# A change to a kernel

A Trainium2 kernel in raw Bass. Each change is traced through the code before it is run; then its result is given, and at the end why.

## The inputs

From the reference program:

~~~python
kernel_name = 'mk_conv_attn_hybrid_d2_conv_nchw256_r2_5ba38e'
~~~

The reference program's inputs, by name, type and shape:

~~~text
x: float32 [2, 128, 32, 32]
L0_conv_wq: float32 [128, 128]
L0_conv_bq: float32 [128]
L0_conv_wk: float32 [128, 128]
L0_conv_bk: float32 [128]
L0_conv_wv: float32 [128, 128]
L0_conv_bv: float32 [128]
L0_conv_gamma: float32 [128]
L0_conv_beta: float32 [128]
L1_attn_Wqkv: float32 [128, 3072]
L1_attn_bqkv: float32 [3072]
L1_attn_W0: float32 [1024, 128]
L1_attn_b0: float32 [128]
L1_ffn_Wr: float32 [128, 8]
L1_ffn_br: float32 [8]
L1_ffn_W1: float32 [8, 128, 256]
L1_ffn_b1: float32 [8, 256]
L1_ffn_W2: float32 [8, 256, 128]
L1_ffn_b2: float32 [8, 128]
L1_ffn_gamma: float32 [128]
L1_ffn_beta: float32 [128]
~~~

## The kernel

This version passes the check below. Parts that the changes do not touch are left out, as marked.

~~~python
from contextlib import ExitStack
import concourse.bass as bass
from concourse import mybir
F32 = mybir.dt.float32
BF16 = mybir.dt.bfloat16
F32R = mybir.dt.float32r
U32 = mybir.dt.uint32
ALU = mybir.AluOpType
ACT = mybir.ActivationFunctionType
AX_X = mybir.AxisListType.X
P = 128
NEG = -1.0e30
BIG = 3.0e38
BAND_KEYS = 362
def build(nc, t):
    x_in, out = t["x"], t["out"]
    B, C, H, W = x_in.shape
    HW = H * W
    N = B * HW
    assert C == P and W == 32 and B == 2
    GN_SIZE = C // 32
    BAND = BAND_KEYS
    KEYS = 3 * P
    BLOCKS = HW // P
    RUN = 16
    LINES = HW // RUN
    SHEARED = HW + RUN * RUN
    BUFS = 4
    D = C
    HEADS = t["L1_attn_Wqkv"].shape[1] // (3 * D)
    GROUP_AT = [0]
    for r in range(3):
        GROUP_AT.append(GROUP_AT[-1] + (HW - r + 2) // 3)
    SCORE_SCALE = float(D) ** -0.5
    TILES = HW // P
    PER_IMAGE = TILES
    E = t["L1_ffn_Wr"].shape[1]
    FF = t["L1_ffn_W1"].shape[2]
    FC = FF // P
    TOPK = 2
    CAPACITY = float(-(-N * 1.25 // E))
    def segments(section, image):
        first_row = (2 * section + image) * HW
        pieces = []
        for r in range(3):
            lo, hi = GROUP_AT[r], GROUP_AT[r + 1]
            cuts = [lo] + [c for c in (512,) if lo < c < hi] + [hi]
            for a, b in zip(cuts, cuts[1:]):
                pieces.append((a, b - a, (first_row + r) % 3, (first_row + r) // 3 + a - lo))
        return pieces
    def groups(section, image):
        first_row = (2 * section + image) * HW
        return [(GROUP_AT[r], GROUP_AT[r + 1], (first_row + r) % 3, (first_row + r) // 3) for r in range(3)]
    ctx = ExitStack()
    with ctx:
        def sb(name, shape, dt=F32):
            return ctx.enter_context(nc.sbuf_tensor(name, shape, dt))
        def sem(name):
            return ctx.enter_context(nc.semaphore(name))
        ps = ctx.enter_context(nc.psum_tensor("ps", [P, 8 * 512], F32))
        def bank(n, lo=0, hi=512, rows=P):
            return ps[0:rows, n * 512 + lo:n * 512 + hi]
        def slot(n, lo=0, hi=1024):
            return ps[:, n * 1024 + lo:n * 1024 + hi]
# ... lines 65 to 75 left out
        NVEC = 8
        NROWS = NVEC + E * FC + E
        NCOLS = NROWS + 3 * HEADS
        cols = sb("cols", [P, NCOLS])
        VEC = {n: cols[:, i:i + 1] for i, n in enumerate(
# ... lines 81 to 86 left out
        bqkv_q = sb("bqkv_q", [P, 3, HEADS])
        w0 = sb("w0", [P, HEADS, D])
        w1 = sb("w1", [P, E, FF])
        w2 = sb("w2", [P, E, FC, D])
# ... lines 91 to 95 left out
        with ExitStack() as conv_only:
            conv_k_hi, conv_k_lo = (
                conv_only.enter_context(nc.sbuf_tensor(n, [P, 2, HW], F32R)) for n in ("conv_k_hi", "conv_k_lo"))
# ... lines 99 to 105 left out
        ROWS = N // P
# ... lines 107 to 113 left out
        with ExitStack() as early:
            probs = early.enter_context(nc.sbuf_tensor("probs", [P, BUFS, KEYS], F32))
            probsT = early.enter_context(nc.sbuf_tensor("probsT", [P, BUFS, KEYS], F32))
            conv_q_hi = early.enter_context(nc.sbuf_tensor("conv_q_hi", [P, N], F32R))
            conv_q_lo = early.enter_context(nc.sbuf_tensor("conv_q_lo", [P, N], F32R))
        with ExitStack() as middle:
            kT_hi, kT_lo, qT_hi, qT_lo = (
                middle.enter_context(nc.sbuf_tensor(n, [P, 2, HW], F32R)) for n in ("kT_hi", "kT_lo", "qT_hi", "qT_lo"))
        with ExitStack() as values_phase:
            t1, _, xs = (values_phase.enter_context(nc.sbuf_tensor(n, shape, F32)) for n, shape in (
# ... lines 124 to 134 left out
        with ExitStack() as key_input:
            xk = key_input.enter_context(nc.sbuf_tensor("xk", [P, 2, HW], F32))
        fold = sb("fold", [P, HEADS, 3, D])
        with ExitStack() as conv_mask:
            band = conv_mask.enter_context(nc.sbuf_tensor("band_sb", [P, PER_IMAGE, BAND], BF16))
# ... lines 140 to 158 left out
        FOLD_BANKS = 3 * HEADS // 4
        FOLD_AT = (5, 7, 6, 5, 7, 6)
        def wvT(n):
            place = xv[:, :, :].rearrange("p b n -> p (b n)") if n < 4 else \
                vtok[:, :, :, :].rearrange("p b n c -> p (b n c)")[:, 0:N]
            return place[:, n % 4 * 512:(n % 4 + 1) * 512]
        def wvT_block(n):
            return wvT(n // 4)[:, n % 4 * D:(n % 4 + 1) * D]
# ... lines 167 to 178 left out
        x_in_sem = sem("x_landed")
        mask_in = sem("mask_landed")
        conv_w_in, cols_in, wqkv_in, w0_in, ffn_in = (sem(n) for n in (
            "conv_w_landed", "cols_landed", "wqkv_landed", "w0_landed", "ffn_landed"))
        out_sem = sem("out_stored")
# ... lines 184 to 187 left out
        ws_ready = [sem(f"ws_ready{b}") for b in range(2)]
        cb_ps, cb_sb = (sem(n) for n in ("cb_ps", "cb_sb"))
        k_ps, k_sb, k_lo_sb, q_ps, q_sb, q_lo_sb, v_ps, v_sb = (sem(n) for n in (
            "k_ps", "k_sb", "k_lo_sb", "q_ps", "q_sb", "q_lo_sb", "v_ps", "v_sb"))
# ... lines 192 to 199 left out
        def ln_sems(k):
            return {n: sem(f"ln{k}_{n}") for n in (
                "mean", "centred", "square", "var", "sqrt", "rstd", "spread", "out")}
        LN = [ln_sems(k) for k in range(3)]
# ... lines 204 to 220 left out
        LN_PARTS = [((0, 1, 2, 3),), ((0, 1, 2, 3),), ((0, 1, 2), (3,))]
        CONV_TILES = N // P
        LAG_T, LAG_V = 2, 3
        CONV_STEPS = CONV_TILES + LAG_V
        CHUNKS = HW // 512
        def score_bank(n):
            return n % 3
        def out_bank(n):
            return 3 + n % 3
        def conv_at(step, lag):
            return step - lag if 0 <= step - lag < CONV_TILES else None
        def of_chunk(c):
            return c // CHUNKS, c % CHUNKS * 512
        def shift_at(b, j):
            return bank((j - 1) % 3, 0, 1) if b == 0 else bank(4, j, j + 1)
        FIRST_JOBS = (("k", 0), ("q", 0), ("k", 1))
        STEP_JOB = {0: ("v", 0), 1: ("q", 1), 2: ("v", 1), 4: ("k", 2), 5: ("q", 2), 6: ("k", 3), 7: ("v", 2),
                    9: ("q", 3), 10: ("v", 3)}
        STEP_OF = {job: s for s, job in STEP_JOB.items()}
        JOB_BANK = dict(zip(FIRST_JOBS, (6, 7, 5))) | {job: 6 + n % 2 for n, job in enumerate(STEP_JOB.values())}
        PREVIOUS_IN_BANK = dict(zip(STEP_JOB.values(), FIRST_JOBS[:2] + tuple(STEP_JOB.values())))
        def sheared(b, i):
            start = conv_e[:, b, i * P:i * P + P]
            return bass.AP(tensor=start.tensor, offset=start.offset,
                           ap=[list(start.ap[0]), [RUN, P // RUN], [RUN + 1, RUN]])
        THIRDS = ((0, 22, 0), (22, 43, 2), (43, 64, 1))
        def in_loop(eng, first, end, body, *tail):
            for i in range(first):
                body(i)
            with eng.Fori(first, end) as i:
                body(i)
            for i in tail:
                body(i)
        def at_head(h):
            return slice(h, h + 1) if isinstance(h, int) else bass.ds(h, 1)
        def head_jobs(last, keys_at, queries_at):
            jobs = []
            for b in range(2):
                name, image = (("", 1), ("next ", 0))[b]
                for n in range(TILES):
                    for kind, at in (("keys", keys_at), ("queries", queries_at)):
                        if n == at and not (b and last):
                            jobs.append((name + kind, image, 0))
                    jobs.append(("score", b, n))
            return jobs
        def tensor_jobs(last):
            return head_jobs(last, 1, 1)
        def scalar_jobs(last):
            return head_jobs(last, 0, 1)
        def vector_jobs(last):
            return head_jobs(last, 1, 1)
        PRE = 2
        PER_HEAD = 2 * TILES + 4
        SLOTS = 4
        block = ctx.enter_context(nc.Block())
        @block.sync
        def _(sp):
            for b in range(2):
                sp.dma_start(xq[:, b * HW:(b + 1) * HW], t["x_queries"][:, b, :]).then_inc(xq_in[b], 16)
                sp.dma_start(xk[:, b, :], t["x_keys"][:, b, :]).then_inc(xk_in[b], 16)
            sp.wait_ge(xq_in[1], 16)
            sp.dma_start(wqkv[:, :, :, :],
                         t["L1_attn_Wqkv"].rearrange("c (j d h) -> c j d h", j=3, h=HEADS)).then_inc(wqkv_in, 16)
            sp.dma_start(x[:, :].rearrange("p (b n) -> p b n", b=2), x_in.rearrange("b c h w -> c b (h w)"))\
                .then_inc(x_in_sem, 16)
            sp.dma_start(w1[:, :, :], t["L1_ffn_W1"].rearrange("e c f -> c e f")).then_inc(ffn_in, 16)
            sp.dma_start(w2[:, :, :, :],
                         t["L1_ffn_W2"].rearrange("e (g f) c -> f e g c", f=P)).then_inc(ffn_in, 16)
            sp.dma_start(wr[:, :], t["L1_ffn_Wr"]).then_inc(ffn_in, 16)
            sp.dma_start(br[:, :], t["L1_ffn_br"].rearrange("(a e) -> a e", a=1)).then_inc(ffn_in, 16)
            of = out.rearrange("b c h w -> c b (h w)")
            for n in range(4):
                sp.wait_ge(out_ready, n + 1)
                b, half = n // 2, n % 2
                sp.dma_start(of[:, b, half * 512:(half + 1) * 512],
                             conv_o[:, n * 512:(n + 1) * 512]).then_inc(out_sem, 16)
            sp.wait_ge(out_sem, 64)
        @block.gpsimd
        def _(pool):
            g = nc.gpsimd
            count = [0]
            def step(inst):
                inst.then_inc(pool_step, 1)
                count[0] += 1
                pool.wait_ge(pool_step, count[0])
            g.memset(norm_eps[:, :], 1e-5).then_inc(norm_consts, 1)
            step(g.memset(ident[:, :], 0.0))
            g.affine_select(out=ident[:, :], in_=ident[:, :], compare_op=ALU.not_equal, fill=1.0, base=0,
                            pattern=[[-1, P]], channel_multiplier=1).then_inc(ident_made, 1)
            pool.wait_ge(ident_made, 1)
            g.tensor_copy(ident_b[:, :], ident[:, :]).then_inc(consts, 1)
            g.memset(ones[:, :], 1.0).then_inc(consts, 1)
            g.memset(mean_w[:, :], 1.0 / C).then_inc(consts, 1)
            gv = group_w[:, :].rearrange("p (g k) -> p g k", k=GN_SIZE)
            step(g.memset(group_w[:, :], 1.0 / GN_SIZE))
            step(g.affine_select(out=gv, in_=gv, compare_op=ALU.is_ge, fill=0.0, base=0,
                                 pattern=[[-GN_SIZE, C // GN_SIZE], [0, GN_SIZE]], channel_multiplier=1))
            step(g.affine_select(out=gv, in_=gv, compare_op=ALU.is_ge, fill=0.0, base=GN_SIZE - 1,
                                 pattern=[[GN_SIZE, C // GN_SIZE], [0, GN_SIZE]], channel_multiplier=-1))
            g.tensor_tensor(apart_w[:, :], ident[:, :], group_w[:, :], ALU.subtract).then_inc(consts, 1)
            step(g.memset(mean_window[:, :], 0.0))
            g.memset(mean_window[:, ROWS - 1:ROWS], 1.0 / C).then_inc(norm_consts, 1)
            step(g.memset(row_sel[:, :, :], 0.0))
            g.affine_select(out=row_sel[:, :, :], in_=row_sel[:, :, :], compare_op=ALU.not_equal, fill=1.0,
                            base=0, pattern=[[-1, ROWS], [0, P]], channel_multiplier=1).then_inc(norm_consts, 1)
            step(g.memset(head_sel[:, :, :], 0.0))
            for part in range(3):
                inst = g.affine_select(out=head_sel[:, :, :], in_=head_sel[:, :, :], compare_op=ALU.not_equal,
                                       fill=1.0, base=-part * HEADS, pattern=[[-1, HEADS], [0, P]],
                                       channel_multiplier=1)
                if part < 2:
                    step(inst)
# ... lines 333 to 346 left out
            def stage(h):
                src = wqkv[:, :, :, at_head(h)].rearrange("p j d o -> p j (d o)")
                g.tensor_copy(w_head[:, 0, :, :], src).then_inc(staged, 1)
                g.tensor_tensor(w_head[:, 1, :, :], src, score_scale[:, 0:1].broadcast_to([P, 3 * D])
                                .rearrange("p (j d) -> p j d", j=3), ALU.mult).then_inc(staged, 1)
# ... lines 352 to 359 left out
            def queries_remainder(b, count):
                pool.wait_ge(q_full, count * 3 + 3)
                g.tensor_tensor(qT_lo[:, b, :], queries_full, qT_hi[:, b, :].bitcast(F32), ALU.subtract)\
                    .then_inc(q_split, 1)
# ... lines 364 to 367 left out
                    if b == 0:
                        queries_remainder(1, h * 2 + 1)
                        if last:
                            for image in range(2):
                                for lo, hi, _, tok in groups(2, image):
                                    g.tensor_copy(xv[:, image, lo:hi], xn[:, tok:tok + hi - lo])\
                                        .then_inc(xv_ready, 1)
                        else:
                            pool.wait_ge(job_ps, PRE + h * PER_HEAD + tensor_jobs(False).index(("queries", 1, 0)) + 1)
                            stage(h + 1)
                    elif not last:
                        queries_remainder(0, h * 2 + 2)
                    pool.wait_ge(tile_maxed, h * (4 * TILES) + (b + 1) * 2 * TILES)
                    g.tensor_copy(diag_all[:, bass.ds(h * (2 * TILES) + b * TILES, TILES)], diag8[:, b, :])\
                        .then_inc(diag_saved, 1)
            in_loop(pool, 1, HEADS - 1, head, HEADS - 1)
            def stage_values(h2):
                for p in range(2):
                    if not (isinstance(h2, int) and h2 == 0):
                        pool.wait_ge(xs_used[1], h2 * 2 + p - 1)
                    pair = h2 * 2 + p
                    g.tensor_copy(sel_h[:, p, :], head_sel[:, at_head(pair), :].rearrange("p o m -> p (o m)"))\
                        .then_inc(v_staged[p], 1)
                    g.tensor_copy(fold_h[:, p, :, :], fold[:, at_head(pair), :, :]
                                  .rearrange("p o j d -> p (o j) d")).then_inc(v_staged[p], 1)
            in_loop(pool, 1, HEADS // 2, stage_values)
            for c in range(4):
                pool.wait_ge(xn_hi_ready, c + 1)
                at = slice(c * 512, (c + 1) * 512)
                g.tensor_tensor(xn_lo[:, at], xn[:, at], xn_hi[:, at].bitcast(F32), ALU.subtract)\
                    .then_inc(xn_lo_ready, 1)
            pool.wait_ge(idx_ready, 2)
            pool.wait_ge(xs_used[1], HEADS)
            for b in range(2):
                for k in range(TOPK):
                    n = b * TOPK + k
                    e = pool.value_load(top_i[0:1, b, k:k + 1], min_val=0, max_val=E - 1)
                    chosen = w1[:, bass.ds(e, 1), :].rearrange("p o f -> p (o f)")
                    g.tensor_copy(w1_hi[:, b, k, :], chosen).then_inc(w1_ready, 1)
                    pool.wait_ge(w1_ready, 2 * n + 1)
                    g.tensor_tensor(w1_lo[:, b, k, :], chosen, w1_hi[:, b, k, :].bitcast(F32), ALU.subtract)\
                        .then_inc(w1_ready, 1)
        @block.scalar
        def _(act):
            a = nc.scalar
            act.dma_start(conv_wT[:, :, :], t["conv_wT"]).then_inc(conv_w_in, 16)
            act.dma_start(cols[:, :], t["columns"]).then_inc(cols_in, 16)
            act.dma_start(band[:, :, :], t["band"]).then_inc(mask_in, 16)
            act.wait_ge(mask_in, 16)
            act.dma_start(w0[:, :, :], t["L1_attn_W0"].rearrange("(d h) c -> d h c", h=HEADS)).then_inc(w0_in, 16)
            probes = [0]
            def load_table(function):
                n = probes[0]
                probes[0] += 1
                a.activation(table_probe[:, n:n + 1], ones[:, 0:1], function)
            act.wait_ge(consts, 2)
            load_table(ACT.Sqrt)
            def group_root(b):
                act.wait_ge(gn_apart, b + 1)
                a.activation(st[:, 16 + b:17 + b], bank(5 - 2 * b, 1, 2), ACT.Square).then_inc(gn_square, 1)
                act.wait_ge(gn_var, b + 1)
                a.activation(st[:, 20 + b:21 + b], bank(3 + b, 2, 3), ACT.Sqrt, bias=norm_eps[:, :])\
                    .then_inc(gn_root, 1)
            act.wait_ge(norm_consts, 1)
            group_root(0)
            group_root(1)
            load_table(ACT.Exp)
            def take_keys(c):
                b, lo = of_chunk(c)
                act.wait_ge(k_ps, c + 1)
                a.activation(conv_k_hi[:, b, lo:lo + 512], bank(JOB_BANK["k", c]), ACT.Identity,
                             bias=conv_b[:, 1, b:b + 1]).then_inc(k_sb, 1)
            def take_queries(c):
                act.wait_ge(q_ps, c + 1)
                a.activation(conv_q_hi[:, c * 512:(c + 1) * 512], bank(JOB_BANK["q", c]), ACT.Identity,
                             bias=conv_b[:, 0, c // 2:c // 2 + 1]).then_inc(q_sb, 1)
            def take_job(kind, c):
                if kind == "k":
                    take_keys(c)
                elif kind == "q":
                    take_queries(c)
            act.wait_ge(cb_sb, 3)
            for kind, c in FIRST_JOBS:
                take_job(kind, c)
            for s in range(CONV_STEPS):
                n = conv_at(s, LAG_T)
                if n is not None:
                    act.wait_ge(ct_ps, n + 1)
                    a.copy(probsT[:, n % BUFS, :], bank(out_bank(n), 0, KEYS)).then_inc(ct_sb, 1)
                n = conv_at(s, 0)
                if n is not None:
                    act.wait_ge(cm_sb, n + 1)
                    a.activation(probs[:, n % BUFS, 0:BAND], probs[:, n % BUFS, 0:BAND], ACT.Exp,
                                 bias=negmax[:, n % BUFS:n % BUFS + 1], scale=-1.0,
                                 accum_out=psums[:, n % BUFS:n % BUFS + 1]).then_inc(ce_sb, 1)
                n = conv_at(s, LAG_V)
                if n is not None:
                    b, i = n // PER_IMAGE, n % PER_IMAGE
                    act.wait_ge(co_ps, n + 1)
                    if n == 0:
                        act.wait_ge(zeroed, 2)
                    a.activation(sheared(b, i), bank(out_bank(n), KEYS, 512).rearrange("p (j r) -> p j r", r=RUN),
                                 ACT.Identity, bias=conv_b[:, 2, b:b + 1]).then_inc(cx_sb, 1)
                if s in STEP_JOB:
                    if STEP_JOB[s] == ("k", CHUNKS):
                        act.wait_ge(cb_sb, 6)
                    take_job(*STEP_JOB[s])
            load_table(ACT.Sqrt)
            def take_transposed(first, end):
                for n in range(first, end):
                    act.wait_ge(f_T_ps, n + 1)
                    a.copy(wvT(n), bank(n)).then_inc(f_T_sb, 1)
            def take_folded(first, end):
                for n in range(first, end):
                    act.wait_ge(f_m_ps, n + 1)
                    a.copy(fold_flat[:, n * 512:(n + 1) * 512], bank(FOLD_AT[n])).then_inc(f_m_sb, 1)
            take_transposed(0, 2)
            act.wait_ge(bn_eps, 1)
            a.activation(st[:, 26:27], st[:, 26:27], ACT.Sqrt).then_inc(bn_root, 1)
            take_transposed(2, 4)
            act.wait_ge(bn_aff, 1)
            act.wait_ge(folded, 2)
            for b in range(2):
                for lo, hi, _ in THIRDS:
                    a.activation(conv_e[:, b, lo * RUN:hi * RUN], conv_e[:, b, lo * RUN:hi * RUN], ACT.Relu,
                                 scale=st[:, 30:31], bias=st[:, 31:32]).then_inc(bn_relu, 1)
            take_transposed(4, FOLD_BANKS)
            def squares_of(k):
                for c in range(4):
                    act.wait_ge(LN[k]["centred"], c + 1)
                    a.activation(squares[:, c * 512:(c + 1) * 512], centred[:, c * 512:(c + 1) * 512],
                                 ACT.Square).then_inc(LN[k]["square"], 1)
            def root(k, n, var_bank):
                act.wait_ge(LN[k]["var"], n + 1)
                a.activation(rstd[:, n, :], bank(var_bank, 0, P, rows=ROWS), ACT.Sqrt, bias=norm_eps[0:ROWS, :])\
                    .then_inc(LN[k]["sqrt"], 1)
            squares_of(0)
            take_folded(0, 2)
            act.wait_ge(norm_consts, 3)
            root(0, 0, 4)
            load_table(ACT.Exp)
            take_folded(2, FOLD_BANKS)
            act.wait_ge(bq_ready, 1)
            def evacuate(kind, b, h, s, count):
                section = 1 if "keys" in kind else 0
                dst, bias = (kT_hi, bqkv) if section else (qT_hi, bqkv_q)
                if section == 0 and not (isinstance(count, int) and count == 0):
                    act.wait_ge(q_split, count)
                for lo, hi, j, _ in groups(section, b):
                    a.activation(dst[:, b, lo:hi], slot(s, lo, hi), ACT.Identity, bias=bias[:, j, at_head(h)])\
                        .then_inc(hi_ready, 1)
                if section == 0:
                    for lo, hi, j, _ in groups(section, b):
                        a.activation(queries_full[:, lo:hi], slot(s, lo, hi), ACT.Identity,
                                     bias=bias[:, j, at_head(h)]).then_inc(q_full, 1)
# ... lines 523 to 525 left out
            def head(h):
                last = isinstance(h, int) and h == HEADS - 1
                scores = 0
                for kind, b, tile in scalar_jobs(last):
                    n = tensor_jobs(last).index((kind, b, tile))
                    s = (PRE + n) % SLOTS
                    if kind == "score":
# ... lines 533 to 536 left out
                        if not (isinstance(h, int) and h == 0 and scores <= 2):
                            act.wait_ge(exp_done, h * (2 * TILES) + scores - 2)
                        a.activation(exps[:, scores % 2, :], slot(s), ACT.Exp, bias=nmax_all[:, at],
                                     accum_out=sum_all[:, at]).then_inc(exp_done, 1)
                    else:
# ... lines 542 to 544 left out
            act.wait_ge(a_sum, 1)
            a.activation(a_all[:, :], a_rest[:, :], ACT.Exp).then_inc(a_exp, 1)
            for b in range(2):
                act.wait_ge(aT_ps, b + 1)
                a.copy(aT[:, b, :], bank(6 + b, rows=9 * HEADS).bitcast(BF16)[:, 0:HW]).then_inc(aT_sb, 1)
            load_table(ACT.Sqrt)
            squares_of(1)
            root(1, 0, 0)
            load_table(ACT.Exp)
            act.wait_ge(t1_ready, 6)
            a.activation(x1[:, :], t1[:, :], ACT.Identity, bias=VEC["L1_ffn_beta"]).then_inc(t1_beta, 1)
# ... lines 556 to 558 left out
            for n, (src, e_at, col) in enumerate((
                    (bank(2, 0, 2 * E).rearrange("p (b e) -> p b e", b=2), 2, 0), (rt[:, 5, :, :], 6, 3))):
                act.wait_ge(r_in, n + 1)
                for b in range(2):
                    a.activation(rt[:, e_at, b, :], src[:, b, :], ACT.Exp, bias=rs_[:, col, b:b + 1],
                                 accum_out=rs_[:, col + 1, b:b + 1]).then_inc(r_exp, 1)
            act.wait_ge(r_in, 3)
            a.activation(rs_[:, 8, :], rs_[:, 7, :], ACT.Exp).then_inc(r_exp, 1)
            load_table(ACT.Gelu)
            def gelu(n):
                b, k = n // 4, n % 2
# ... lines 570 to 581 left out
            def square(c):
                act.wait_ge(LN[2]["centred"], c + 1)
                a.activation(squares[:, c * 512:(c + 1) * 512], centred[:, c * 512:(c + 1) * 512],
                             ACT.Square).then_inc(LN[2]["square"], 1)
            for n in range(8):
                gelu(n)
                if n in (5, 7):
                    square((n - 5) // 2)
            load_table(ACT.Sqrt)
            square(2)
            root(2, 0, 0)
            square(3)
            root(2, 1, 6)
        @block.tensor
        def _(pe):
            mm = nc.tensor.matmul
            pe.wait_ge(ident_made, 1)
            pe.wait_ge(consts, 4)
            def group_apart(b):
                pe.wait_ge(gn_stats, b + 1)
                mm(bank(5 - 2 * b, 1, 2), apart_w[:, :], st[:, 4 + 2 * b:5 + 2 * b], start=True, stop=True)
                mm(bank(5 - 2 * b, 0, 1), group_w[:, :], st[:, 4 + 2 * b:5 + 2 * b], start=True, stop=True)
                mm(bank(3 + b, 2, 3), group_w[:, :], st[:, 5 + 2 * b:6 + 2 * b], start=True, stop=False)\
                    .then_inc(gn_apart, 1)
            def group_variance(b):
                pe.wait_ge(gn_square, b + 1)
                mm(bank(3 + b, 2, 3), group_w[:, :], st[:, 16 + b:17 + b], start=False, stop=True)\
                    .then_inc(gn_var, 1)
            def mean_shift(b, j):
                mm(shift_at(b, j), conv_ws[:, b, j, :], st[:, 18 + b:19 + b],
                   start=True, stop=True).then_inc(cb_ps, 1)
            group_apart(0)
            group_variance(0)
            pe.wait_ge(conv_w_in, 16)
            def project_job(kind, c):
                to = JOB_BANK[kind, c]
                if kind == "v":
                    b, lo = of_chunk(c)
                    for k in range(4):
                        last = mm(bank(to, k * P, (k + 1) * P), xk[:, b, lo + k * P:lo + (k + 1) * P],
                                  conv_ws[:, b, 2, :], start=True, stop=True)
                    last.then_inc(v_ps, 1)
                elif kind == "k":
                    b, lo = of_chunk(c)
                    mm(bank(to), conv_ws[:, b, 1, :], xk[:, b, lo:lo + 512], start=True, stop=True)\
                        .then_inc(k_ps, 1)
                else:
                    mm(bank(to), conv_ws[:, c // 2, 0, :], xq[:, c * 512:(c + 1) * 512], start=True, stop=True)\
                        .then_inc(q_ps, 1)
            def taken(kind, c):
                pe.wait_ge({"k": k_lo_sb, "q": q_lo_sb, "v": v_sb}[kind], c + 1)
            pe.wait_ge(ws_ready[0], 1)
            mean_shift(0, 1)
            pe.wait_ge(xk_in[0], 16)
            project_job("k", 0)
            pe.wait_ge(ws_ready[0], 2)
            mean_shift(0, 0)
            project_job("q", 0)
            project_job("k", 1)
            pe.wait_ge(ws_ready[0], 3)
            mean_shift(0, 2)
            group_apart(1)
            group_variance(1)
            def step_job(s):
                if s not in STEP_JOB:
                    return
                taken(*PREVIOUS_IN_BANK[STEP_JOB[s]])
                if STEP_JOB[s] == ("k", CHUNKS):
                    pe.wait_ge(ws_ready[1], 2)
                    pe.wait_ge(xk_in[1], 16)
                    pe.wait_ge(xq_in[1], 16)
                project_job(*STEP_JOB[s])
            pe.wait_ge(mask_in, 16)
            pe.wait_ge(zeroed, 1)
            for s in range(CONV_STEPS):
                n = conv_at(s, 0)
                if n is not None:
                    b, i = n // PER_IMAGE, n % PER_IMAGE
                    taken("k", CHUNKS * b + min((i * P + BAND - 1) // 512, CHUNKS - 1))
                    taken("q", CHUNKS * b + i // 4)
                    if n >= 3:
                        pe.wait_ge(cm_sb, n - 2)
                    q_at = slice(n * P, (n + 1) * P)
                    first, split = i * P, min(BAND, HW - i * P)
                    mm(bank(score_bank(n), 0, BAND), ident_b[:, :], band[:, i, :], start=True, stop=False,
                       skip_group_check=True)
                    for queries, keys in ((conv_q_hi, conv_k_hi), (conv_q_hi, conv_k_lo), (conv_q_lo, conv_k_hi)):
                        for lo, hi, key in ((0, split, first), (split, BAND, 0)):
                            if lo < hi:
                                last = mm(bank(score_bank(n), lo, hi), queries[:, q_at],
                                          keys[:, b, key:key + hi - lo], start=False,
                                          stop=queries is conv_q_lo, skip_group_check=True)
                    last.then_inc(cs_ps, 1)
                n = conv_at(s, LAG_T)
                if n is not None:
                    if n >= 3:
                        pe.wait_ge(cx_sb, n - 2)
                    if n == 0:
                        pe.wait_ge(cb_sb, 3)
                    if n == 1:
                        pe.wait_ge(cb_sb, 6)
                    if n == 2:
                        taken("k", 1)
                    pe.wait_ge(cn_sb, n + 1)
                    for k in range(3):
                        last = nc.tensor.transpose(bank(out_bank(n), k * P, (k + 1) * P),
                                                   probs[:, n % BUFS, k * P:(k + 1) * P], ident[:, :])
                    last.then_inc(ct_ps, 1)
                n = conv_at(s, LAG_V)
                if n is not None:
                    b, i = n // PER_IMAGE, n % PER_IMAGE
                    taken("v", CHUNKS * b + min((i + 2) // 4, CHUNKS - 1))
                    pe.wait_ge(ct_sb, n + 1)
                    for k in range(3):
                        last = mm(bank(out_bank(n), KEYS, 512), vtok[:, b, (i + k) % BLOCKS, :],
                                  probsT[:, n % BUFS, k * P:(k + 1) * P], start=(k == 0), stop=(k == 2))
                    last.then_inc(co_ps, 1)
                step_job(s)
                if s == 0:
                    pe.wait_ge(ws_ready[1], 2)
                    for j in (1, 0, 2):
                        mean_shift(1, j)
            pe.wait_ge(wqkv_in, 16)
            pe.wait_ge(cx_sb, N // P)
            for n in range(3 * HEADS):
                last = nc.tensor.transpose(bank(n // 4, n % 4 * D, (n % 4 + 1) * D), wqkv[:, n % 3, :, n // 3],
                                           ident[:, :])
                if n % 4 == 3:
                    last.then_inc(f_T_ps, 1)
            pe.wait_ge(w0_in, 16)
            for h in range(HEADS):
                last = mm(bank(6, 3 * h, 3 * h + 3), w0[:, h, :], bqkv[:, :, h], start=True, stop=True)
            last.then_inc(vb_ps, 1)
            def fold_products(n):
                if n == 2:
                    pe.wait_ge(vb_sb, 1)
                elif n > 2:
                    pe.wait_ge(f_m_sb, n - 2)
                for m in range(4 * n, 4 * n + 4):
                    last = mm(bank(FOLD_AT[n], m % 4 * D, (m % 4 + 1) * D), wvT_block(m), w0[:, m // 3, :],
                              start=True, stop=True)
                last.then_inc(f_m_ps, 1)
            def channel_means(k, c, source, name, n):
                mm(bank(n), mean_w[:, :], source[:, c * 512:(c + 1) * 512], start=True, stop=True)\
                    .then_inc(LN[k][name], 1)
            def variances(k, part, n, c):
                chunks = LN_PARTS[k][part]
                pe.wait_ge(LN[k]["square"], c + 1)
                for i in range(4 * c, 4 * c + 4):
                    last = mm(bank(n, 0, P, rows=ROWS), mean_window[:, ROWS - 1 - i:2 * ROWS - 1 - i],
                              squares[:, i * P:(i + 1) * P], start=i == 4 * chunks[0],
                              stop=i == 4 * chunks[-1] + 3)
                if c == chunks[-1]:
                    last.then_inc(LN[k]["var"], 1)
            def spread(k, c, n):
                part = [c in chunks for chunks in LN_PARTS[k]].index(True)
                pe.wait_ge(LN[k]["rstd"], part + 1)
                for i in range(4 * c, 4 * c + 4):
                    last = mm(bank(n, i % 4 * P, (i % 4 + 1) * P), row_sel[:, i, :], rstd[:, part, :],
                              start=True, stop=True)
                last.then_inc(LN[k]["spread"], 1)
# ... lines 743 to 766 left out
            def project(kind, b, s):
                section = 1 if "keys" in kind else 0
                for at, n, j, tok in segments(section, b):
                    last = mm(slot(s, at, at + n), w_head[:, 1 - section, j, :], xn[:, tok:tok + n], start=True, stop=True)
                last.then_inc(job_ps, 1)
# ... lines 772 to 826 left out
            def broadcast(h, p, b):
                if not (isinstance(h, int) and h == 0):
                    pe.wait_ge(xs_sb[b], h)
                for half in range(2):
                    last = mm(slot(2 + b, half * 512, (half + 1) * 512), sel_h[:, p, :],
                              aT[:, b, half * 512:(half + 1) * 512], start=True, stop=True)
                last.then_inc(ab_ps[b], 1)
            def value_products(h, p, b):
                pe.wait_ge(xs_sb[b], h + 1)
                for at, n, j, _ in segments(2, b):
                    last = mm(slot(b, at, at + n), fold_h[:, p, j, :], xs[:, b, at:at + n],
                              start=False, stop=False, skip_group_check=True)
                last.then_inc(xs_used[b], 1)
            def values(h2):
                for p in range(2):
                    h = h2 * 2 + p
                    pe.wait_ge(v_staged[p], h2 * 2 + 2)
                    broadcast(h, p, 0)
                    if not (isinstance(h, int) and h == 0):
                        value_products(h - 1, 1 - p, 1)
                    broadcast(h, p, 1)
                    value_products(h, p, 0)
# ... lines 849 to 894 left out
            def last_means(c):
                pe.wait_ge(u_ready, c + 1)
                if c >= 2:
                    pe.wait_ge(LN[2]["centred"], c - 1)
                channel_means(2, c, tokens_out, "mean", 6 + c % 2)
# ... lines 900 to 908 left out
                    variances(2, 0, 0, 0)
                    variances(2, 0, 0, 1)
            variances(2, 0, 0, 2)
            last_means(3)
            for c in range(3):
                spread(2, c, 1 + c)
            pe.wait_ge(u_ready, 4)
            variances(2, 1, 6, 3)
            spread(2, 3, 4)
        @block.vector
        def _(dve):
            v = nc.vector
            count = [0]
            def step(inst):
                inst.then_inc(dve_step, 1)
                count[0] += 1
                dve.wait_ge(dve_step, count[0])
            def image_stats(b):
                dve.wait_ge(xq_in[b], 16)
                for half in range(2):
                    at = b * HW + half * 512
                    v.bn_stats(bn6[:, 2 * b + half, :], xq[:, at:at + 512]).then_inc(dve_step, 1)
                count[0] += 2
                dve.wait_ge(dve_step, count[0])
                v.bn_aggr(st[:, 4 + 2 * b:6 + 2 * b], bn6[:, 2 * b:2 * b + 2, :]).then_inc(gn_stats, 1)
            def image_rstd(b):
                dve.wait_ge(gn_var, b + 1)
                v.tensor_copy(st[:, 18 + b:19 + b], bank(5 - 2 * b, 0, 1)).then_inc(gn_rstd, 1)
                dve.wait_ge(gn_root, b + 1)
                v.reciprocal(st[:, 22 + b:23 + b], st[:, 20 + b:21 + b]).then_inc(gn_rstd, 1)
            def shift_bias(b, j):
                dve.wait_ge(cb_ps, (1, 0, 2).index(j) + 1 if b == 0 else 6)
                if j == 0:
                    inst = v.tensor_scalar(conv_b[:, 0, b:b + 1], shift_at(b, 0), VEC["L0_conv_bq"], -1.0,
                                           ALU.add, ALU.mult)
                else:
                    inst = v.tensor_scalar(conv_b[:, j, b:b + 1], shift_at(b, j), -1.0,
                                           VEC[("L0_conv_bq", "L0_conv_bk", "L0_conv_bv")[j]], ALU.mult, ALU.add)
                inst.then_inc(cb_sb, 1)
            image_stats(0)
            image_rstd(0)
            dve.wait_ge(gn_rstd, 2)
            dve.wait_ge(conv_w_in, 16)
            for j, sign in ((1, 1.0), (0, -1.0), (2, 1.0)):
                v.tensor_scalar(conv_ws[:, 0, j, :], conv_wT[:, j, :], st[:, 22:23], sign, ALU.mult, ALU.mult)\
                    .then_inc(ws_ready[0], 1)
            dve.wait_ge(cols_in, 16)
            shift_bias(0, 1)
            shift_bias(0, 0)
            image_stats(1)
            shift_bias(0, 2)
            image_rstd(1)
            dve.wait_ge(cb_sb, 3)
            def keys_lo(c):
                b, lo = of_chunk(c)
                dve.wait_ge(k_sb, c + 1)
                at = slice(lo, lo + 512)
                v.scalar_tensor_tensor(conv_k_lo[:, b, at], bank(JOB_BANK["k", c]),
                                       conv_b[:, 1, b:b + 1], conv_k_hi[:, b, at].bitcast(F32),
                                       ALU.add, ALU.subtract).then_inc(k_lo_sb, 1)
            def queries_lo(c):
                dve.wait_ge(q_sb, c + 1)
                at = slice(c * 512, (c + 1) * 512)
                v.scalar_tensor_tensor(conv_q_lo[:, at], bank(JOB_BANK["q", c]), conv_b[:, 0, c // 2:c // 2 + 1],
                                       conv_q_hi[:, at].bitcast(F32), ALU.add, ALU.subtract).then_inc(q_lo_sb, 1)
            def values_of(c):
                b, lo = c // CHUNKS, c % CHUNKS * 4
                dve.wait_ge(v_ps, c + 1)
                v.tensor_copy(vtok[:, b, lo:lo + 4, :].rearrange("p n c -> p (n c)"), bank(JOB_BANK["v", c]))\
                    .then_inc(v_sb, 1)
            take_job = {"k": keys_lo, "q": queries_lo, "v": values_of}
            stats = [0]
            def channel_stats(b, lo, hi, tiles):
                dve.wait_ge(cx_sb, tiles)
                v.bn_stats(bn6[:, stats[0], :], conv_e[:, b, lo:hi]).then_inc(dve_step, 1)
                stats[0] += 1
                count[0] += 1
            def fold_sheared(b):
                dve.wait_ge(cx_sb, (b + 1) * PER_IMAGE)
                v.tensor_tensor(conv_e[:, b, 0:SHEARED - HW], conv_e[:, b, 0:SHEARED - HW], conv_e[:, b, HW:SHEARED],
                                ALU.add).then_inc(folded, 1)
                dve.wait_ge(folded, b + 1)
            for kind, c in FIRST_JOBS:
                take_job[kind](c)
            for s in range(CONV_STEPS):
                n = conv_at(s, 0)
                if n is not None:
                    w = n % BUFS
                    if n >= BUFS:
                        dve.wait_ge(ct_ps, n - BUFS + 1)
                    dve.wait_ge(cs_ps, n + 1)
                    tgt = bank(score_bank(n), 0, BAND)
                    v.tensor_scalar(probs[:, w, 0:BAND], tgt, 0.0, -NEG, ALU.is_equal, ALU.mult).then_inc(cg_sb, 1)
                    dve.wait_ge(cg_sb, n + 1)
                    v.tensor_tensor_reduce(out=probs[:, w, 0:BAND], in0=tgt, in1=probs[:, w, 0:BAND],
                                           scale=1.0, scalar=BIG, op0=ALU.add, op1=ALU.min,
                                           accum_out=negmax[:, w:w + 1]).then_inc(cm_sb, 1)
                n = conv_at(s, 1)
                if n is not None:
                    w = n % BUFS
                    dve.wait_ge(ce_sb, n + 1)
                    v.reciprocal(precip[:, w:w + 1], psums[:, w:w + 1]).then_inc(cr_sb, 1)
                    dve.wait_ge(cr_sb, n + 1)
                    v.tensor_scalar(probs[:, w, 0:BAND], probs[:, w, 0:BAND], precip[:, w:w + 1], None, ALU.mult)\
                        .then_inc(cn_sb, 1)
                if s == 1:
                    for j in (1, 0, 2):
                        shift_bias(1, j)
                    dve.wait_ge(cb_sb, 6)
                if s - 1 in STEP_JOB:
                    take_job[STEP_JOB[s - 1][0]](STEP_JOB[s - 1][1])
                if s == PER_IMAGE + LAG_V:
                    fold_sheared(0)
                    channel_stats(0, 0, 512, PER_IMAGE)
                    channel_stats(0, 512, HW, PER_IMAGE)
            channel_stats(1, 256, 768, 14)
            channel_stats(1, 768, 896, 15)
            channel_stats(1, 896, HW, 16)
            fold_sheared(1)
            channel_stats(1, 0, 256, 16)
            dve.wait_ge(dve_step, count[0])
            step(v.bn_aggr(st[:, 24:26], bn6[:, :, :]))
            v.tensor_scalar(st[:, 26:27], st[:, 25:26], 1e-5, None, ALU.add).then_inc(bn_eps, 1)
            dve.wait_ge(bn_root, 1)
            step(v.reciprocal(st[:, 26:27], st[:, 26:27]))
            step(v.tensor_tensor(st[:, 30:31], st[:, 26:27], VEC["L0_conv_gamma"], ALU.mult))
            step(v.tensor_tensor(st[:, 27:28], st[:, 24:25], st[:, 30:31], ALU.mult))
            v.tensor_tensor(st[:, 31:32], VEC["L0_conv_beta"], st[:, 27:28], ALU.subtract).then_inc(bn_aff, 1)
            dve.wait_ge(vb_ps, 1)
            v.tensor_copy(vb[:, :, :], bank(6, 0, 3 * HEADS).rearrange("p (h j) -> p j h", j=3)).then_inc(vb_sb, 1)
            dve.wait_ge(x_in_sem, 16)
            for b in range(2):
                for n, (lo, hi, first) in enumerate(THIRDS):
                    x_at, x1_at = (whole[:, b * HW:(b + 1) * HW].rearrange("p (j r) -> p j r", r=RUN)[:, first::3, :]
                                   for whole in (x, x1))
                    dve.wait_ge(bn_relu, 3 * b + n + 1)
                    v.tensor_tensor(x1_at, x_at,
                                    conv_e[:, b, lo * RUN:hi * RUN].rearrange("p (j r) -> p j r", r=RUN),
                                    ALU.add).then_inc(x1_ready, 1)
            def centre(k, c, source, n):
                dve.wait_ge(LN[k]["mean"], c + 1)
                v.tensor_tensor(centred[:, c * 512:(c + 1) * 512], source[:, c * 512:(c + 1) * 512], bank(n),
                                ALU.subtract).then_inc(LN[k]["centred"], 1)
            def reciprocals(k, n):
                dve.wait_ge(LN[k]["sqrt"], n + 1)
                v.reciprocal(rstd[:, n, :], rstd[:, n, :]).then_inc(LN[k]["rstd"], 1)
            def normalise(k, c, spread_bank, out_to, sums=None):
                dve.wait_ge(LN[k]["spread"], c + 1)
                at = slice(c * 512, (c + 1) * 512)
                if sums is None:
                    inst = v.tensor_tensor(out_to[:, at], centred[:, at], bank(spread_bank), ALU.mult)
                else:
                    inst = v.tensor_tensor_reduce(out=out_to[:, at], in0=bank(spread_bank), in1=centred[:, at],
                                                  scale=1.0, scalar=0.0, op0=ALU.mult, op1=ALU.add, accum_out=sums)
                inst.then_inc(LN[k]["out"], 1)
# ... lines 1064 to 1071 left out
            def keys_remainder(b, h, s, count):
                dve.wait_ge(hi_ready, 6 if isinstance(count, int) and count == 0 else count * 6 + 3)
                for lo, hi, j, _ in groups(1, b):
                    inst = v.scalar_tensor_tensor(kT_lo[:, b, lo:hi], slot(s, lo, hi), bqkv[:, j, at_head(h)],
                                                  kT_hi[:, b, lo:hi].bitcast(F32), ALU.add, ALU.subtract)
                inst.then_inc(k_split, 1)
# ... lines 1078 to 1109 left out
            def by_tile(tile):
                return tile[:, :].rearrange("p (h n) -> p n h", h=HEADS)
            def part(n, source):
                v.tensor_copy(a3[:, :, :, n, :],
                              source[:, :].rearrange("p (h n o) -> p n o h", h=HEADS, o=1)
                              .broadcast_to([P, 2 * TILES, 3, HEADS])).then_inc(a3_ready, 1)
                dve.wait_ge(a3_ready, n + 1)
# ... lines 1117 to 1122 left out
            def scale_tokens(h):
                for b in range(2):
                    dve.wait_ge(ab_ps[b], h + 1)
                    if not (isinstance(h, int) and h == 0):
                        dve.wait_ge(xs_used[b], h)
                    v.tensor_tensor(xs[:, b, :], xv[:, b, :], slot(2 + b), ALU.mult).then_inc(xs_sb[b], 1)
# ... lines 1129 to 1139 left out
            def chunk_mean(c):
                dve.wait_ge(LN[1]["out"], c + 1)
                v.tensor_scalar(mbb[:, c, :], ones[:, :], mb[:, c:c + 1], 1.0 / HW, ALU.mult, ALU.mult)\
                    .then_inc(mb_ready, 1)
# ... lines 1144 to 1149 left out
            def softmax_input(src, col):
                v.tensor_reduce(rs_[:, col, :], src, AX_X, ALU.max, negate=True).then_inc(r_in, 1)
            def softmax_output(n, e_at, out_at, col):
                dve.wait_ge(r_exp, n)
                step(v.reciprocal(rs_[:, col + 1, :], rs_[:, col, :]))
                for b in range(2):
                    v.tensor_scalar(rt[:, out_at, b, :], rt[:, e_at, b, :], rs_[:, col + 1, b:b + 1], None,
                                    ALU.mult).then_inc(dve_step, 1)
                count[0] += 2
                dve.wait_ge(dve_step, count[0])
# ... lines 1160 to 1202 left out
            def finish(c):
                dve.wait_ge(LN[2]["out"], c + 1)
                v.scalar_tensor_tensor(conv_o[:, c * 512:(c + 1) * 512], centred[:, c * 512:(c + 1) * 512],
                                       VEC["L1_ffn_gamma"], x1[:, c * 512:(c + 1) * 512], ALU.mult, ALU.add)\
                    .then_inc(out_ready, 1)
            def hidden_remainder(n):
                for f in range(FC):
                    dve.wait_ge(h_sb, 2 * n + f + 1)
                    if n >= 2:
                        dve.wait_ge(y_ps, n - 1)
                    v.tensor_tensor(hid_lo[:, n % 2, f, :], hid[:, n % 2, f, :], hid_hi[:, n % 2, f, :].bitcast(F32),
                                    ALU.subtract).then_inc(h_lo, 1)
            def residual(c):
                dve.wait_ge(y_ps, 2 * c + 2)
                v.scalar_tensor_tensor(tokens_out[:, c * 512:(c + 1) * 512], bank(4 + c % 2),
                                       b2sum[:, c // 2:c // 2 + 1], xn[:, c * 512:(c + 1) * 512], ALU.add, ALU.add)\
                    .then_inc(u_ready, 1)
# ... lines 1220 to 1238 left out
_INS = ["x", "L0_conv_wq", "L0_conv_bq", "L0_conv_wk", "L0_conv_bk", "L0_conv_wv", "L0_conv_bv",
        "L0_conv_gamma", "L0_conv_beta", "L1_attn_Wqkv", "L1_attn_bqkv", "L1_attn_W0", "L1_attn_b0",
        "L1_ffn_Wr", "L1_ffn_br", "L1_ffn_W1", "L1_ffn_b1", "L1_ffn_W2", "L1_ffn_b2",
        "L1_ffn_gamma", "L1_ffn_beta"]
def kernel(**inputs):
# ... lines 1244 to 1249 left out
    for name in _INS:
        a = np.ascontiguousarray(inputs[name])
        arrays[f"in_{name}"] = a
        tensors[name] = nc.dram_tensor(f"in_{name}", a.shape, mybir.dt.from_np(a.dtype), kind="ExternalInput").ap()
    tensors["out"] = nc.dram_tensor("out_0", inputs["x"].shape, F32, kind="ExternalOutput").ap()
# ... lines 1255 to 1282 left out
    for name, a in layouts.items():
        arrays[f"laid_{name}"] = np.ascontiguousarray(a)
        tensors[name] = nc.dram_tensor(f"laid_{name}", a.shape, mybir.dt.from_np(a.dtype), kind="ExternalInput").ap()
# ... lines 1286 to 1289 left out
~~~

## The check

Each version is built for the chip and then run in the instruction-level simulator with its race detector on. The run must end, and the outputs must be finite and agree with the reference within bounds. A version can fail by a data race, a semaphore race, a deadlock, NaN or inf, wrong values, a read of memory that it has not written, or a refusal by the build. The simulator fills memory that was never written with NaN and refuses most reads of bytes that still belong to an earlier tile.

## Change 1, to the kernel above

~~~diff
--- before.py
+++ after.py
@@ -281,6 +281,7 @@
             sp.wait_ge(xq_in[1], 16)
             sp.dma_start(wqkv[:, :, :, :],
                          t["L1_attn_Wqkv"].rearrange("c (j d h) -> c j d h", j=3, h=HEADS)).then_inc(wqkv_in, 16)
+            sp.dma_start(w0[:, :, :], t["L1_attn_W0"].rearrange("(d h) c -> d h c", h=HEADS)).then_inc(w0_in, 16)
             sp.dma_start(x[:, :].rearrange("p (b n) -> p b n", b=2), x_in.rearrange("b c h w -> c b (h w)"))\
                 .then_inc(x_in_sem, 16)
             sp.dma_start(w1[:, :, :], t["L1_ffn_W1"].rearrange("e c f -> c e f")).then_inc(ffn_in, 16)
@@ -413,8 +414,6 @@
             act.dma_start(conv_wT[:, :, :], t["conv_wT"]).then_inc(conv_w_in, 16)
             act.dma_start(cols[:, :], t["columns"]).then_inc(cols_in, 16)
             act.dma_start(band[:, :, :], t["band"]).then_inc(mask_in, 16)
-            act.wait_ge(mask_in, 16)
-            act.dma_start(w0[:, :, :], t["L1_attn_W0"].rearrange("(d h) c -> d h c", h=HEADS)).then_inc(w0_in, 16)
             probes = [0]
             def load_table(function):
                 n = probes[0]
@@ -422,16 +421,16 @@
                 a.activation(table_probe[:, n:n + 1], ones[:, 0:1], function)
             act.wait_ge(consts, 2)
             load_table(ACT.Sqrt)
-            def group_root(b):
+            def group_square(b):
                 act.wait_ge(gn_apart, b + 1)
                 a.activation(st[:, 16 + b:17 + b], bank(5 - 2 * b, 1, 2), ACT.Square).then_inc(gn_square, 1)
+            def group_root(b):
                 act.wait_ge(gn_var, b + 1)
                 a.activation(st[:, 20 + b:21 + b], bank(3 + b, 2, 3), ACT.Sqrt, bias=norm_eps[:, :])\
                     .then_inc(gn_root, 1)
             act.wait_ge(norm_consts, 1)
+            group_square(0)
             group_root(0)
-            group_root(1)
-            load_table(ACT.Exp)
             def take_keys(c):
                 b, lo = of_chunk(c)
                 act.wait_ge(k_ps, c + 1)
@@ -446,9 +445,14 @@
                     take_keys(c)
                 elif kind == "q":
                     take_queries(c)
-            act.wait_ge(cb_sb, 3)
-            for kind, c in FIRST_JOBS:
-                take_job(kind, c)
+            act.wait_ge(cb_sb, 1)
+            take_keys(0)
+            group_square(1)
+            act.wait_ge(cb_sb, 2)
+            take_queries(0)
+            group_root(1)
+            load_table(ACT.Exp)
+            take_keys(1)
             for s in range(CONV_STEPS):
                 n = conv_at(s, LAG_T)
                 if n is not None:
@@ -465,6 +469,7 @@
                     b, i = n // PER_IMAGE, n % PER_IMAGE
                     act.wait_ge(co_ps, n + 1)
                     if n == 0:
+                        act.wait_ge(cb_sb, 3)
                         act.wait_ge(zeroed, 2)
                     a.activation(sheared(b, i), bank(out_bank(n), KEYS, 512).rearrange("p (j r) -> p j r", r=RUN),
                                  ACT.Identity, bias=conv_b[:, 2, b:b + 1]).then_inc(cx_sb, 1)
@@ -637,11 +642,11 @@
             pe.wait_ge(ws_ready[0], 2)
             mean_shift(0, 0)
             project_job("q", 0)
+            group_apart(1)
             project_job("k", 1)
+            group_variance(1)
             pe.wait_ge(ws_ready[0], 3)
             mean_shift(0, 2)
-            group_apart(1)
-            group_variance(1)
             def step_job(s):
                 if s not in STEP_JOB:
                     return
@@ -954,11 +959,8 @@
                     .then_inc(ws_ready[0], 1)
             dve.wait_ge(cols_in, 16)
             shift_bias(0, 1)
+            image_stats(1)
             shift_bias(0, 0)
-            image_stats(1)
-            shift_bias(0, 2)
-            image_rstd(1)
-            dve.wait_ge(cb_sb, 3)
             def keys_lo(c):
                 b, lo = of_chunk(c)
                 dve.wait_ge(k_sb, c + 1)
@@ -988,8 +990,11 @@
                 v.tensor_tensor(conv_e[:, b, 0:SHEARED - HW], conv_e[:, b, 0:SHEARED - HW], conv_e[:, b, HW:SHEARED],
                                 ALU.add).then_inc(folded, 1)
                 dve.wait_ge(folded, b + 1)
-            for kind, c in FIRST_JOBS:
-                take_job[kind](c)
+            dve.wait_ge(cb_sb, 2)
+            keys_lo(0)
+            queries_lo(0)
+            image_rstd(1)
+            shift_bias(0, 2)
             for s in range(CONV_STEPS):
                 n = conv_at(s, 0)
                 if n is not None:
@@ -1011,7 +1016,10 @@
                     dve.wait_ge(cr_sb, n + 1)
                     v.tensor_scalar(probs[:, w, 0:BAND], probs[:, w, 0:BAND], precip[:, w:w + 1], None, ALU.mult)\
                         .then_inc(cn_sb, 1)
+                if s == 0:
+                    keys_lo(1)
                 if s == 1:
+                    dve.wait_ge(cb_sb, 3)
                     for j in (1, 0, 2):
                         shift_bias(1, j)
                     dve.wait_ge(cb_sb, 6)
~~~

### Trace

1. The hunks in order.
 - sync: a `w0` load is added, incrementing `w0_in` by 16.
 - scalar: that load and `act.wait_ge(mask_in, 16)` leave.
 - scalar: `group_root` is split into `group_square` (banks 5/3, column 1, `gn_square`) and `group_root` (banks 3/4, column 2, `gn_root`).
 - scalar: first jobs become `take_keys(0)`, `group_square(1)`, `take_queries(0)`, `group_root(1)`, Exp table, `take_keys(1)`, with `cb_sb` waits of 1 and 2. A wait of 3 is put before the first conv output.
 - tensor: `group_apart(1)` moves before `project_job("k", 1)`, and `group_variance(1)` before `mean_shift(0, 2)`.
 - vector: `image_stats(1)` moves before `shift_bias(0, 0)`. Then come `cb_sb` 2, `keys_lo(0)`, `queries_lo(0)`, `image_rstd(1)`, `shift_bias(0, 2)`.
 - vector: `keys_lo(1)` goes to s == 0, and a `cb_sb` 3 wait goes to s == 1.

2. `w0`. There is still one increment of 16, and the printed consumer is `pe.wait_ge(w0_in, 16)` before the `vb_ps` products. The access pattern is unchanged, and SP issues plain DMAs. Does anything rest on the removed ACT wait for the mask? The printed reader of `band` is the tensor engine, which has its own `pe.wait_ge(mask_in, 16)`. Closed.

3. Is there a deadlock in the new prologue?
 - PE: `mean_shift(0, 1)` gives `cb_ps` 1, then k0 gives `k_ps` 1, `mean_shift(0, 0)` gives `cb_ps` 2, and q0 follows. `group_apart(1)` needs `gn_stats` 2.
 - DVE: `shift_bias(0, 1)` on `cb_ps` 1 gives `cb_sb` 1; `image_stats(1)` needs only `xq_in[1]` and gives `gn_stats` 2; `shift_bias(0, 0)` gives `cb_sb` 2.
 - ACT: k0 on `cb_sb` 1, square on `gn_apart` 2, q0 on `cb_sb` 2, root on `gn_var` 2, then k1.
 - PE `group_variance(1)` needs `gn_square` 2, which ACT gives before it needs `gn_var` 2.
 - DVE `queries_lo(0)` needs `q_sb` 1, and `image_rstd(1)` needs `gn_var` 2 and `gn_root` 2; all come. No cycle appears.

4. Does the early `group_apart(1)` collide in bank 3 with ACT's `bank(3 + b, 2, 3)` for b = 0? `image_rstd(0)` waits `gn_root` 1 before the DVE goes on to `gn_stats` 2, which PE awaits. Ordered. Is the open bank-4 accumulation broken by the k1 matmul between its halves? k1 writes bank 5; the Trainium skill's PSUM page says a first matmul clears written bits only in its own bank and the quadrants written, so bank 4 keeps its bits. The k1 write into bank 5 follows `ws_ready[0]` 2, after the DVE's `gn_rstd` 2 wait and ACT's root. Closed.

5. Biases. `take_keys(1)` reads column 1 of `conv_b` (after `cb_sb` 1). q0 and q1 use column 0 (after 2). The first `sheared` output, at s = 3, uses column 2 and now waits `cb_sb` 3. k2, at s = 4, waits 6. The DVE waits `cb_sb` 2 before both remainders. `cb_sb` is incremented by the DVE alone, in order. The Exp probe count is unchanged, so `table_probe` columns are the same.

6. `keys_lo(1)` at s == 0 waits `k_sb` 2. PE first needs `k_lo_sb` 2 at s = 2, where (256 + 361) // 512 = 1. The DVE's s = 0 needs only `cs_ps` 1, from a score needing k0 and q0. Bank 5 is reused by transposes of n = 2 after `taken("k", 1)`. Closed.

7. The shift columns share the score banks: `shift_at(0, j)` is bank 0 for j = 1, bank 2 for j = 0, bank 1 for j = 2. Which waits keep the scores behind the DVE's reads? Score 0 (bank 0) awaits `k_lo_sb` 1, after `shift_bias(0, 1)` and `cb_sb` 2. Score 2 (bank 2) likewise comes after `shift_bias(0, 0)`. Those two close.

8. Score 1 goes to bank 1, columns 0 to 361, at s = 1. The bank-1 reader is `shift_bias(0, 2)` at column 0. Before the change, `dve.wait_ge(cb_sb, 3)` stood ahead of `keys_lo(0)`, so `k_lo_sb` 1 implied that read was done. Now `shift_bias(0, 2)` comes after `keys_lo(0)` and `queries_lo(0)`. PE waits up to this write:
 - s = 0: `taken("k", 0)` and `taken("q", 0)`: both now precede the read.
 - `step_job(0)`: the job ("v", 0) replaces ("k", 0) in bank 6, so `k_lo_sb` 1 again.
 - `pe.wait_ge(ws_ready[1], 2)`, then `mean_shift(1, j)` into bank 4.
 - s = 1: (128 + 361) // 512 = 0 gives `k_lo_sb` 1; 1 // 4 = 0 gives `q_lo_sb` 1; n >= 3 is false; the `LAG_T` branch is not yet active.

9. Does `ws_ready[1]` close it? Its increments are not printed; the printed vector prologue raises only `ws_ready[0]`. Image 1's scaled weights need the reciprocal in `st[:, 23:24]`, published by `image_rstd(1)` through `gn_rstd`. `shift_bias(0, 2)` now follows that reciprocal, where earlier it preceded `image_rstd(1)`. So the chain through the reciprocal does not cover the bank-1 read. No printed wait does: PE's `cb_sb` 3 is at s = 2, and the DVE's new `cb_sb` 3 wait at s == 1 holds only the DVE.

10. The consequence is a PE write to bank 1, column 0 included, against a VectorE read of the same bytes, with no ordering edge. The PSUM page of the Trainium skill says TensorE writing and VectorE reading one bank and quadrant at once is a collision, not arbitrated. Typical timing would probably let the small DVE read finish first, yet a race detector judges the missing edge.

11. Weighing. Deadlock, accumulation bits, bias columns and the `w0` move all close. The one open access is score 1's write into bank 1 against `shift_bias(0, 2)`; only an unprinted wait behind `ws_ready[1]` could order it. The forecast is a data race on PSUM bank 1.

Verdict before the run: it fails with a data race (chance of passing: 23 in 100).

### Result

The version failed with a data race.

~~~text
PsumBankConflict: PSUM bank conflict (core 0): PE WRITE(ps) and the earlier DVE READ(ps) both use PSUM bank 1, partitions 0-31, and nothing orders them: the earlier instruction is DVE instruction #18 and engine PE is only synchronized with DVE instructions through #17.
Prior Instruction I-2483 : DVE TensorScalarPtr wait:S[cb_ps]>=3 out=[dt.float32@conv_b_set+4:[[6, 128], [1, 1]]] in=[dt.float32@ps_set+512:[[4096, 128], [1, 1]], -1, dt.float32@cols_set+2:[[56, 128], [1, 1]]] op0=AluOpType.mult reverse0=False op1=AluOpType.add reverse1=False apply_transpose=False is_tensor_scalar_addr=False is_scalar_tensor_tensor=False is_tensor_tensor_scan=False negate_second_output=False  update:S[cb_sb]++1
Current Instruction I-1201 :  PE Matmult wait:S[q_lo_sb]>=1 out=[dt.float32@ps_set+512:[[4096, 128], [1, 362]]] in=[dt.bfloat16@band_sb_set+362:[[2896, 128], [1, 362]], dt.bfloat16@ident_b_set:[[128, 128], [1, 128]]] start_tensor_calc=True stop_tensor_calc=False tile_size=(128, 128) tile_position=(0, 0) 
Prior Instruction Traceback:
  File 
~~~

## Trying a fix

Steps 8 to 10 found it: DVE #18 is `shift_bias(0, 2)`, PE's I-1201 is score 1's first write to bank 1, and #17 is `image_rstd(1)`'s reciprocal. PE must wait for `cb_sb` 3 there; the moved DVE order can stay.

~~~diff
--- before.py
+++ after.py
@@ -667,4 +667,6 @@
                     if n >= 3:
                         pe.wait_ge(cm_sb, n - 2)
+                    if n == 1:
+                        pe.wait_ge(cb_sb, 3)
                     q_at = slice(n * P, (n + 1) * P)
                     first, split = i * P, min(BAND, HW - i * P)
~~~

The third `cb_sb` increment comes from `shift_bias(0, 2)` itself, so score 1 follows the read. The DVE reaches it after `cb_ps` 3, `gn_var` 2 and `gn_root` 2, none of which needs score 1, so no cycle forms. Increments 4 to 6 follow the DVE's own wait for 3. Banks 3, 4 and 5 keep their orderings, bank 4 through the likely reciprocal wait behind `ws_ready[1]`. A left-out line is the remaining risk. Chance of passing: 90 in 100.

The patched version passed the check.

The run confirms that the single added wait cures the fault; the patched version was not run on a chip. All hunks of the change stay. Given up is the overlap of score 1 with `shift_bias(0, 2)`. PE's later `pe.wait_ge(cb_sb, 3)` in the `LAG_T` branch, at s = 2, is now redundant. The forecast's ordering for bank 4 rests on a guess at the left-out `ws_ready[1]` lines; the message supports it, since the printed waits carry PE only through DVE #15, the `queries_lo(0)` instruction, while the message has PE synchronized through #17, the reciprocal.

## Why change 1 failed

In the passing kernel the DVE ran `shift_bias(0, 2)` and `dve.wait_ge(cb_sb, 3)` before `keys_lo(0)`, so PE's waits on `k_lo_sb` and `q_lo_sb` implied that the read was over. In the change both remainders come before the read, so the same waits no longer imply it.

The deciding rule is the check's: one bank and 32-partition quadrant, two engines, nothing ordering them. The Trainium skill's PSUM page adds that an overlap raises `PSUM_COLLISION` and can corrupt the read. A chip is exposed whenever the two overlap; whether they would in time was not run.

The trace in hindsight. The forecast was right. Step 8 decided it, by listing PE's waits up to score 1 and finding none past the bank-1 read; step 7 supplied the map from shift columns to score banks. Both hold.

Step 9 leaned partly on left-out lines: the increments of `ws_ready[1]` are not printed. The message settles that doubt, since PE's knowledge of the DVE stops one instruction short of the read. Step 10's remark on likely timing is a guess that no run shows.

The closures for deadlock, accumulation bits and biases in steps 3 to 6 fit the patched version, which passed with one added wait. The trace named no second fault.

To carry over. When a PSUM read moves later on its engine, past increments that another engine waits on, check every later access by another engine to that bank and quadrant, reads included, for a wait or a chain of waits that still implies the read is done.
